# A change to a kernel

A Trainium2 kernel in raw Bass. Each change is traced through the code before it is run; then its result is given, and at the end why.

## The inputs

From the reference program:

~~~python
kernel_name = 'mk_hybrid_d4_jaxref_r8_e2a317'
~~~

The reference program's inputs, by name, type and shape:

~~~text
L0_attn_a_x: float32 [4, 512, 128]
L0_attn_a_rms1_w: float32 [128]
L0_attn_a_rms2_w: float32 [128]
L0_attn_a_in_proj_w: float32 [512, 128]
L0_attn_a_conv_w: float32 [256, 4]
L0_attn_a_conv_b: float32 [256]
L0_attn_a_x_proj_w: float32 [40, 256]
L0_attn_a_dt_proj_w: float32 [256, 8]
L0_attn_a_dt_proj_b: float32 [256]
L0_attn_a_A_log: float32 [256, 16]
L0_attn_a_D_skip: float32 [256]
L0_attn_a_out_proj_w: float32 [128, 256]
L0_attn_a_fc1_w: float32 [256, 128]
L0_attn_a_fc1_b: float32 [256]
L0_attn_a_fc2_w: float32 [256, 256]
L0_attn_a_fc2_b: float32 [256]
L0_attn_a_fc3_w: float32 [128, 256]
L0_attn_a_fc3_b: float32 [128]
L0_attn_b_Wq: float32 [128, 128]
L0_attn_b_bq: float32 [128]
L0_attn_b_Wk: float32 [128, 128]
L0_attn_b_bk: float32 [128]
L0_attn_b_Wv: float32 [128, 128]
L0_attn_b_bv: float32 [128]
L0_attn_b_Wo: float32 [128, 128]
L0_attn_b_bo: float32 [128]
L0_ffn_weight: float32 [128, 128]
L0_ffn_alpha: float32 [1]
L0_ffn_bias: float32 [128]
L1_attn_a_Wq: float32 [128, 128]
L1_attn_a_Wk: float32 [128, 128]
L1_attn_a_Wv: float32 [128, 128]
L1_attn_a_Wo: float32 [128, 128]
L1_attn_a_bo: float32 [128]
L1_attn_b_Wq: float32 [16, 128, 64]
L1_attn_b_Wk: float32 [16, 128, 64]
L1_attn_b_Wv: float32 [16, 128, 64]
L1_attn_b_Wp: float32 [1024, 128]
L1_attn_b_bp: float32 [128]
L1_ffn_k0: bool [256, 512]
L1_ffn_k1: bool [512, 512]
L1_ffn_k2: bool [512, 128]
L1_ffn_s0: float32 []
L1_ffn_s1: float32 []
L1_ffn_s2: float32 []
L2_attn_a_WQ: float32 [128, 128]
L2_attn_a_WK: float32 [128, 128]
L2_attn_a_WV: float32 [128, 128]
L2_attn_b_Wq: float32 [128, 128]
L2_attn_b_bq: float32 [128]
L2_attn_b_Wk: float32 [128, 128]
L2_attn_b_bk: float32 [128]
L2_attn_b_Wv: float32 [128, 128]
L2_attn_b_bv: float32 [128]
L2_attn_b_Wo: float32 [128, 128]
L2_attn_b_bo: float32 [128]
L2_ffn_gate_w: float32 [128, 8]
L2_ffn_gate_b: float32 [8]
L2_ffn_w1: float32 [8, 128, 512]
L2_ffn_b1: float32 [8, 512]
L2_ffn_w2: float32 [8, 512, 128]
L2_ffn_b2: float32 [8, 128]
L3_attn_a_norm_w: float32 [128]
L3_attn_a_norm_b: float32 [128]
L3_attn_a_W_in: float32 [128, 512]
L3_attn_a_conv_w: float32 [256, 4]
L3_attn_a_conv_b: float32 [256]
L3_attn_a_x_proj_w: float32 [256, 33]
L3_attn_a_dt_w: float32 [256]
L3_attn_a_dt_b: float32 [256]
L3_attn_a_A_log: float32 [256, 16]
L3_attn_a_D: float32 [256]
L3_attn_a_W_out: float32 [256, 128]
L3_attn_b_Wq: float32 [128, 128]
L3_attn_b_bq: float32 [128]
L3_attn_b_Wk: float32 [128, 128]
L3_attn_b_bk: float32 [128]
L3_attn_b_Wv: float32 [128, 128]
L3_attn_b_bv: float32 [128]
L3_attn_b_W1: float32 [128, 128]
L3_attn_b_b1: float32 [128]
L3_attn_b_W2: float32 [128, 16]
L3_attn_b_b2: float32 [16]
L3_ffn_w_gate: int32 [384, 128]
L3_ffn_w_up: int32 [384, 128]
L3_ffn_w_down: int32 [128, 384]
~~~

## The kernel

This version passes the check below. Parts that the changes do not touch are left out, as marked.

~~~python
from contextlib import ExitStack
import concourse.bass as bass
from concourse import mybir
P = 128
BATCH = 4
T = 512
NB = 2
H = 16
DH = P // H
KT = T // P
DI = 2 * P
NS = 16
# ... lines 13 to 30 left out
    def w(self, name, a=0, n=None):
        rows, c0, width = self.cols[name]
        return self.weights[0:rows, c0 + a:c0 + a + (width - a if n is None else n)]
class Stage:
    def __init__(self, g, name):
        self.g, self.nc, self.name, self.sems = g, g.nc, name, []
    def __enter__(self):
        self.ctx, self.sem_ctx = ExitStack(), ExitStack()
        self.to_clear = self.g.spent
        return self
    def __exit__(self, *error):
        self.ctx.close()
        self.g.spent_ctx.close()
        self.g.spent, self.g.spent_ctx = self.sems, self.sem_ctx
    def sem(self, name):
        s = self.sem_ctx.enter_context(self.nc.semaphore(f"{self.name}_{name}"))
        self.sems.append(s)
        return s
    def sb(self, name, shape, dt=F32):
        return self.ctx.enter_context(self.nc.sbuf_tensor(f"{self.name}_{name}", shape, dt))
    def clear_spent(self, sp):
        for s in self.to_clear:
            sp.sem_clear(s)
def bcast(ap, dim, n):
    a = [list(x) for x in ap.ap]
    a.insert(dim, [0, n])
    return bass.AP(tensor=ap.tensor, offset=ap.offset, ap=a)
def widen(col, n):
    return bass.AP(tensor=col.tensor, offset=col.offset, ap=[list(col.ap[0]), [0, n]])
def load_exp_ln(nc):
    nc.scalar.add_instruction(mybir.InstLoadActFuncSet(name=nc.get_next_instruction_name(), act_func_set_id=EXP_LN_SET, engine=mybir.EngineType.Activation))
class Norm:
    def __init__(self, st, mean_bank, var_bank, out=None):
        self.g, self.mb, self.vb = st.g, mean_bank, var_bank
# ... lines 65 to 71 stand in the diff
        self.log = st.sem("ln_log")
        self.rstd = st.sem("ln_rstd")
        self.done = st.sem("ln_done")
# ... lines 75 to 81 stand in the diff
    def scalar(self, act):
        g = self.g
# ... lines 84 to 90 stand in the diff
            act.wait_ge(self.log, b + 1)
            act.activation(self.sq[:, b, :], self.sq[:, b, :], ACT.Exp, scale=-0.5).then_inc(self.rstd, 1)
# ... lines 93 to 103 stand in the diff
        n = g.weights.shape[1]
        cut = 8
        step = -(-n // cut)
        bools = st.sb("bools", [P, boold.shape[1]], U8)
        ints = st.sb("ints", [P, intd.shape[1]], I32)
        absum = st.sb("absum", [P, 1])
        thr = st.sb("thr", [P, 2])
        low = st.sb("low", [P, P])
        loaded, bools_in, ints_in = st.sem("loaded"), st.sem("bools_in"), st.sem("ints_in")
        summed, total, thr_ready, steps = st.sem("summed"), st.sem("total"), st.sem("thr_ready"), st.sem("steps")
        a_ready, taps = st.sem("a_ready"), st.sem("taps")
        with nc.Block() as block:
            @block.sync
            def _(sp):
                for c in range(cut):
                    a, z = c * step, min(n, (c + 1) * step)
                    sp.dma_start(g.weights[:, a:z], wd[:, a:z]).then_inc(loaded, 16)
                sp.dma_start(bools[:, :], boold).then_inc(bools_in, 16)
                sp.dma_start(ints[:, :], intd).then_inc(ints_in, 16)
            @block.vector
            def _(dve):
                dve.wait_ge(loaded, 16 * cut)
                dve.tensor_reduce(absum[:, :], g.w("f0_w"), AX.X, ALU.add, apply_absolute_value=True).then_inc(summed, 1)
                dve.wait_ge(total, 1)
                dve.tensor_scalar(thr[:, 0:1], g.ps[:, 0, 0:1], 1.0 / P, 0.7, ALU.mult, ALU.mult).then_inc(thr_ready, 1)
                dve.wait_ge(thr_ready, 1)
                dve.tensor_scalar(thr[:, 1:2], thr[:, 0:1], -1.0, None, ALU.mult).then_inc(thr_ready, 1)
                dve.wait_ge(thr_ready, 2)
                dve.tensor_scalar(low[:, :], g.w("f0_w"), thr[:, 1:2], None, ALU.is_lt).then_inc(steps, 1)
                dve.tensor_scalar(g.tern[:, :], g.w("f0_w"), thr[:, 0:1], None, ALU.is_gt).then_inc(steps, 1)
                dve.wait_ge(steps, 2)
                dve.tensor_tensor(g.tern[:, :], g.tern[:, :], low[:, :], ALU.subtract).then_inc(steps, 1)
                dve.wait_ge(steps, 3)
                dve.tensor_scalar(g.tern[:, :], g.tern[:, :], g.w("f0_alpha"), None, ALU.mult).then_inc(steps, 1)
# ... lines 138 to 140 left out
                dve.tensor_tensor(g.conn[:, 0:FF], bools[:, 0:FF], g.conn[:, 0:FF], ALU.subtract).then_inc(steps, 1)
                dve.wait_ge(steps, 6)
                dve.tensor_scalar(g.conn[:, 0:FF], g.conn[:, 0:FF], 2.0, None, ALU.mult).then_inc(steps, 1)
                dve.tensor_scalar(g.conn[:, FF:], g.conn[:, FF:], 2.0, 1.0, ALU.mult, ALU.subtract).then_inc(steps, 1)
# ... lines 145 to 151 left out
            def _(pe):
                pe.wait_ge(summed, 1)
                pe.matmul(g.ps[:, 0, 0:1], g.w("mean_mat"), absum[:, :], start=True, stop=True).then_inc(total, 1)
# ... lines 155 to 167 left out
def load_x(g, x_dram, i):
    with Stage(g, "load") as st:
        landed = st.sem("landed")
        with g.nc.Block() as block:
            @block.sync
            def _(sp):
                st.clear_spent(sp)
                sp.sem_clear(g.stored)
                sp.dma_start(g.xs[:, :, :], x_dram[bass.ds(i * NB, NB), :, :].rearrange("b p t -> p b t")).then_inc(landed, 16)
                sp.wait_ge(landed, 16)
def store_x(g, out_dram, i):
    with Stage(g, "store") as st:
        with g.nc.Block() as block:
            @block.sync
            def _(sp):
                st.clear_spent(sp)
                sp.dma_start(out_dram[bass.ds(i * NB, NB), :, :].rearrange("b p t -> p b t"), g.xs[:, :, :]).then_inc(g.stored, 16)
                sp.wait_ge(g.stored, 16)
def ternary_ffn(g, name):
    with Stage(g, name) as st:
        ln = Norm(st, (0, 1), (2, 3))
        out_ready, added = st.sem("out_ready"), st.sem("added")
        with g.nc.Block() as block:
# ... lines 191 to 194 left out
            def _(pe):
                ln.tensor(pe)
                for b in range(NB):
                    pe.wait_ge(ln.done, b + 1)
                    pe.matmul(g.ps[:, 4 + b, :], g.tern[:, :], g.xn[:, b, :], start=True, stop=True).then_inc(out_ready, 1)
# ... lines 200 to 203 left out
            def _(dve):
                ln.vector(dve)
                for b in range(NB):
                    dve.wait_ge(out_ready, b + 1)
                    dve.scalar_tensor_tensor(out=g.xs[:, b, :], in0=g.ps[:, 4 + b, :], scalar=g.w("f0_b"), in1=g.xs[:, b, :],
                                             op0=ALU.add, op1=ALU.add).then_inc(added, 1)
def connection_ffn(g, name):
    w0, w1, w2 = g.conn[:, 0:FF], g.conn[:, FF:FF + FT * FF], g.conn[:, FF + FT * FF:]
    with Stage(g, name) as st:
        ln = Norm(st, (0, 4), (1, 5))
        h = st.sb("h", [P, NB, FT, T])
        hidden, relu, out_ready, added = st.sem("hidden"), st.sem("relu"), st.sem("out_ready"), st.sem("added")
        with g.nc.Block() as block:
# ... lines 217 to 220 left out
            def _(pe):
                ln.tensor(pe)
                for b in range(NB):
                    pe.wait_ge(ln.done, b + 1)
                    for f in range(FT):
                        mm = pe.matmul(g.ps[:, 4 * b + f, :], w0[:, f * P:(f + 1) * P], g.xn[:, b, :], start=True, stop=True)
# ... lines 227 to 247 left out
            def _(dve):
                ln.vector(dve)
                for b in range(NB):
                    dve.wait_ge(out_ready, b + 1)
                    dve.scalar_tensor_tensor(out=g.xs[:, b, :], in0=g.ps[:, 4 * b, :], scalar=g.w("f1_s", 2, 1), in1=g.xs[:, b, :],
                                             op0=ALU.mult, op1=ALU.add).then_inc(added, 1)
def gated_ffn(g, name):
    NH = HID // P
    wg, wu, wd = g.gated[:, 0:HID], g.gated[:, HID:2 * HID], g.gated[:, 2 * HID:]
    with Stage(g, name) as st:
        ln = Norm(st, (0, 4), (1, 5))
# ... lines 259 to 261 left out
        with g.nc.Block() as block:
# ... lines 263 to 266 left out
            def _(pe):
                ln.tensor(pe)
                for b in range(NB):
                    pe.wait_ge(ln.done, b + 1)
                    for f in range(NH):
                        mm = pe.matmul(g.ps[:, 4 * b + f, :], wg[:, f * P:(f + 1) * P], g.xn[:, b, :], start=True, stop=True)
                    mm.then_inc(gate_ready, 1)
                for b in range(NB):
                    pe.wait_ge(half, b + 1)
                    for f in range(NH):
                        mm = pe.matmul(g.ps[:, 4 * b + f, :], wu[:, f * P:(f + 1) * P], g.xn[:, b, :], start=True, stop=True)
# ... lines 278 to 290 left out
            def _(dve):
# ... lines 292 to 301 left out
                for b in range(NB):
                    dve.wait_ge(out_ready, b + 1)
                    dve.tensor_tensor(g.xs[:, b, :], g.xs[:, b, :], g.ps[:, 4 * b + 3, :], ALU.add).then_inc(added, 1)
def expert_ffn(g, name):
    NT = NB * KT
    with Stage(g, name) as st:
        ln = Norm(st, (4, 5), (6, 7))
# ... lines 309 to 325 left out
        with g.nc.Block() as block:
# ... lines 327 to 334 left out
            def _(pe):
                ln.tensor(pe)
                for b in range(NB):
                    pe.wait_ge(ln.done, b + 1)
                    for t in range(KT):
                        mm = pe.matmul(gate[:, b * KT + t, :], g.xn[:, b, t * P:(t + 1) * P], g.w("e2_gw"), start=True, stop=True)
                mm.then_inc(gate_ready, 1)
                def hidden_products(n):
# ... lines 343 to 345 left out
                    for f in range(FT):
# ... lines 347 to 350 left out
                        pe.matmul(g.ps[:, f, :], w1[:, e, f * P:(f + 1) * P], g.xn[:, b, :], start=True, stop=True).then_inc(hidden, 1)
# ... lines 352 to 421 left out
            def _(pool):
                pool.wait_ge(ln.done, NB)
                for n in range(steps):
# ... lines 425 to 428 left out
                    pool.tensor_tensor(g.xs[:, b, :], g.xs[:, b, :], part[:, n % 2, :], ALU.add).then_inc(added, 1)
def single_head_attention(g, name):
    scale = P ** -0.5
    with Stage(g, name) as st:
        ln = Norm(st, (0, 1), (2, 3))
# ... lines 434 to 447 left out
        with g.nc.Block() as block:
# ... lines 449 to 452 left out
            def _(pe):
                ln.tensor(pe)
                for b in range(NB):
                    at = 4 - 4 * b
                    pe.wait_ge(ln.done, b + 1)
                    pe.matmul(g.ps[:, at, :], g.w("s2_wq"), g.xn[:, b, :], start=True, stop=True).then_inc(proj, 1)
                    pe.matmul(g.ps[:, at + 1, :], g.w("s2_wk"), g.xn[:, b, :], start=True, stop=True).then_inc(proj, 1)
                    for t in range(KT):
                        mm = pe.matmul(g.ps[:, at + 2, t * P:(t + 1) * P], g.xn[:, b, t * P:(t + 1) * P], g.w("s2_wv"), start=True, stop=True)
# ... lines 462 to 513 left out
            def _(dve):
# ... lines 515 to 537 left out
                for b in range(NB):
                    dve.wait_ge(out_ready, (b + 1) * KT)
                    dve.tensor_tensor(g.xs[:, b, :], g.xs[:, b, :], g.ps[:, 4 + b, :], ALU.add).then_inc(added, 1)
def linear_attention(g, name):
    NT = NB * KT
    with Stage(g, name) as st:
        ln = Norm(st, (0, 1), (2, 3))
# ... lines 545 to 560 left out
        with g.nc.Block() as block:
# ... lines 562 to 565 left out
            def _(pe):
                ln.tensor(pe)
                for b in range(NB):
                    pe.wait_ge(ln.done, b + 1)
# ... lines 570 to 572 left out
                    pe.matmul(g.ps[:, 4, :], g.w("l1_wq"), g.xn[:, b, :], start=True, stop=True)
                    pe.matmul(g.ps[:, 5, :], g.w("l1_wk"), g.xn[:, b, :], start=True, stop=True)
                    for t in range(KT):
                        pe.matmul(g.ps[:, 6, t * P:(t + 1) * P], g.xn[:, b, t * P:(t + 1) * P], g.w("l1_wk"), start=True, stop=True)
                        mm = pe.matmul(g.ps[:, 7, t * P:(t + 1) * P], g.xn[:, b, t * P:(t + 1) * P], g.w("l1_wv"), start=True, stop=True)
# ... lines 578 to 648 left out
            def _(dve):
# ... lines 650 to 689 left out
                for b in range(NB):
                    dve.wait_ge(out_ready, b + 1)
                    dve.scalar_tensor_tensor(out=g.xs[:, b, :], in0=g.ps[:, b, :], scalar=g.w("l1_bo"), in1=g.xs[:, b, :],
                                             op0=ALU.add, op1=ALU.add).then_inc(added, 1)
def mamba(g, name, w, variant):
# ... lines 695 to 705 left out
    st = Stage(g, name)
    with st:
        ln = Norm(st, (0, 1), (2, 3))
# ... lines 709 to 717 left out
        hs = st.sb("hs", [P, 3, 2, T])
        hc = st.sb("hc", [P, 3, 2, T])
        dbc = st.sb("dbc", [KP, NB, T])
        rest = st.sb("rest", [64, T])
        bc = st.sb("bc", [96, NB, T], BF16)
        y = st.sb("y", [P, NB, 2, T])
        inv_var, again, again_log, again_r, x_mid, x_in, pads = (
            st.sem(n) for n in ("inv_var", "again", "again_log", "again_r", "x_mid", "x_in", "pads"))
        conv, conv_half, conv_tanh, u_ready, z, z_tanh, gate_ready = (
            st.sem(n) for n in ("conv", "conv_half", "conv_tanh", "u_ready", "z", "z_tanh", "gate_ready"))
        xp, xp_in, cut_step, split, dtp, dt_pos, dt_abs, dt_exp, dt_log, dt_sum, dt_ready, dt_ready1 = (
            st.sem(n) for n in ("xp", "xp_in", "cut_step", "split", "dtp", "dt_pos", "dt_abs", "dt_exp", "dt_log", "dt_sum", "dt_ready", "dt_ready1"))
        cleared, decay, b_row, c_row, b_in, c_in, input_ready, scanned, weighed, weighed_pool, summed = (
            st.sem(n) for n in ("cleared", "decay", "b_row", "c_row", "b_in", "c_in", "input_ready", "scanned", "weighed", "weighed_pool", "summed"))
        y_steps, y_ready, out_ready, added, resid = (st.sem(n) for n in ("y_steps", "y_ready", "out_ready", "added", "resid"))
        rms_sq, rms_ms, rms_log, rms_r, rms_out, mlp_h, mlp_in = (
            st.sem(n) for n in ("rms_sq", "rms_ms", "rms_log", "rms_r", "rms_out", "mlp_h", "mlp_in"))
        def decay_banks(n):
            at = DECAY + 2 * (n % 2)
            return g.ps[:, at:at + 2, :]
        def wait_weighed(engine, n):
            if on_pool(n):
                engine.wait_ge(weighed_pool, by_pool(n))
            else:
                engine.wait_ge(weighed, by_dve(n))
        with g.nc.Block() as block:
            @block.sync
            def _(sp):
                st.clear_spent(sp)
            @block.tensor
            def _(pe):
                ln.tensor(pe)
                def convolve(b, f):
# ... lines 751 to 758 stand in the diff
                def project_z(b):
                    if b == 1:
                        pe.wait_ge(again, NB)
                    for f in range(2):
                        mm = pe.matmul(g.ps[:, GATE[b] + f, :], g.w(w + "_in", (2 + f) * P, P), xin[:, b, 3:3 + T], start=True, stop=True)
                    mm.then_inc(z, 1)
                def project_x(b):
                    pe.wait_ge(u_ready, 2 * b + 2)
                    if b == 1:
                        pe.wait_ge(gate_ready, 2)
                    for k in range(2):
                        mm = pe.matmul(g.ps[0:KP, XP[b], :], g.w(w + "_xp", k * KP, KP), u[:, b, k, :], start=(k == 0), stop=(k == 1))
                    mm.then_inc(xp, 1)
                def project_dt(b):
                    pe.wait_ge(xp_in, b + 1)
                    for k in range(2):
                        wt = g.w(w + "_dtw", k * P, P)[96:KP, :]
                        pe.matmul(g.ps[:, DT[b][k], :], wt, dbc[96:KP, b, :], start=True, stop=True).then_inc(dtp, 1)
                def spread_b(n):
                    if n >= 1:
                        pe.wait_ge(b_in, n)
                    if n % NS == 0:
                        pe.wait_ge(split, n // NS + 1)
                    pe.matmul(g.ps[:, B_ROW, :], widen(g.cb[0:96, 384 + n % NS:385 + n % NS], P), bc[:, n // NS, :], start=True, stop=True).then_inc(b_row, 1)
                def spread_c(n):
                    if n >= 1:
                        if on_pool(n - 1):
                            pe.wait_ge(c_in, by_pool(n - 1))
                        else:
                            pe.wait_ge(weighed, by_dve(n - 1))
                    if n % NS == 0:
                        pe.wait_ge(split, n // NS + 1)
                    pe.matmul(g.ps[:, C_ROW, :], widen(g.cb[0:96, 400 + n % NS:401 + n % NS], P), bc[:, n // NS, :], start=True, stop=True).then_inc(c_row, 1)
# ... lines 792 to 818 left out
                        spread_b(n + 2)
                    if n + 1 < steps:
                        spread_c(n + 1)
                    add_state(n)
                for b in range(NB):
                    pe.wait_ge(y_ready, b + 1)
                    if b == 0:
                        pe.wait_ge(scanned, steps)
                    for k in range(2):
                        mm = pe.matmul(g.ps[:, 4 + b, :], g.w(w + "_out", k * P, P), y[:, b, k, :], start=(k == 0), stop=(k == 1))
                    mm.then_inc(out_ready, 1)
                if variant == 0:
                    for b in range(NB):
                        pe.wait_ge(rms_sq, b + 1)
                        pe.matmul(g.ps[:, b, :], g.w("mean_mat"), ln.sq[:, b, :], start=True, stop=True).then_inc(rms_ms, 1)
                    for b in range(NB):
                        pe.wait_ge(rms_out, b + 1)
                        pe.wait_ge(rms_log, NB)
                        for f in range(2):
                            mm = pe.matmul(g.ps[:, 2 * b + f, :], g.w("m0_fc1", f * P, P), y[:, b, 0, :], start=True, stop=True)
                        mm.then_inc(mlp_h, 1)
                    for b in range(NB):
                        pe.wait_ge(mlp_in, 2 * b + 2)
                        for f in range(2):
                            for k in range(2):
                                mm = pe.matmul(g.ps[:, 2 * b + f, :], g.w("m0_fc2", k * 2 * P + f * P, P), u[:, b, k, :], start=(k == 0), stop=(k == 1))
                        mm.then_inc(mlp_h, 1)
                    for b in range(NB):
                        pe.wait_ge(mlp_in, 2 * NB + 2 * b + 2)
                        for k in range(2):
                            mm = pe.matmul(g.ps[:, 6 + b, :], g.w("m0_fc3", k * P, P), du[:, b, k, :], start=(k == 0), stop=(k == 1))
                        mm.then_inc(mlp_h, 1)
            @block.scalar
            def _(act):
# ... lines 853 to 859 stand in the diff
                    act.wait_ge(ln.log, b + 1)
                    act.activation(y[:, b, 1, :], ln.sq[:, b, :], ACT.Exp, scale=-1.0).then_inc(inv_var, 1)
                    act.activation(y[:, b, 0, :], ln.sq[:, b, :], ACT.Exp, scale=-0.5).then_inc(ln.rstd, 1)
                for b in range(NB):
                    act.wait_ge(again, b + 1)
                    act.activation(y[:, b, 1, :], y[:, b, 1, :], ACT.Ln, bias=g.w(eps)).then_inc(again_log, 1)
                    act.wait_ge(again_log, b + 1)
                    act.activation(y[:, b, 1, :], y[:, b, 1, :], ACT.Exp, scale=-0.5).then_inc(again_r, 1)
                def tanh_u(b, f):
                    act.wait_ge(conv_half, 2 * b + f + 1)
                    act.activation(u[:, b, f, :], half[:, b, f, :], ACT.Tanh).then_inc(conv_tanh, 1)
                def tanh_z(b):
                    act.wait_ge(z, b + 1)
                    act.activation(gate[:, b, :, :], g.ps[:, GATE[b]:GATE[b] + 2, :], ACT.Tanh, scale=0.5).then_inc(z_tanh, 1)
                def take_x(b):
                    act.wait_ge(xp, b + 1)
                    act.activation(dbc[:, b, :], g.ps[0:KP, XP[b], :], ACT.Copy).then_inc(xp_in, 1)
                def dt_magnitude(b):
                    for k in range(2):
                        act.wait_ge(dt_pos, 2 * b + k + 1)
                        act.activation(du[:, b, k, :], g.ps[:, DT[b][k], :], ACT.Abs, bias=g.w(w + "_dtb", k, 1)).then_inc(dt_abs, 1)
                    act.wait_ge(dt_abs, 2 * b + 2)
                    act.activation(du[:, b, :, :], du[:, b, :, :], ACT.Exp, scale=-1.0).then_inc(dt_exp, 1)
                def dt_soft(b):
                    act.wait_ge(dt_exp, b + 1)
                    load_exp_ln(g.nc)
                    act.activation(du[:, b, :, :], du[:, b, :, :], ACT.Ln, bias=1.0).then_inc(dt_log, 1)
                def decays(n):
                    b, s = n // NS, n % NS
                    if n >= 2:
                        act.wait_ge(scanned, n - 1)
                    act.wait_ge(dt_sum, b + 1)
                    for k in range(2):
                        ins = act.activation(decay_banks(n)[:, k, 1:], dt[:, b, k, 1:], ACT.Exp, scale=g.A[:, variant, k * NS + s:k * NS + s + 1])
# ... lines 894 to 929 left out
                if variant == 0:
                    for b in range(NB):
                        act.wait_ge(added, b + 1)
                        act.activation(ln.sq[:, b, :], ln.xc[:, b, :], ACT.Square).then_inc(rms_sq, 1)
                    for b in range(NB):
                        act.wait_ge(rms_ms, b + 1)
                        act.activation(ln.sq[:, b, :], g.ps[:, b, :], ACT.Ln, bias=g.w("eps6")).then_inc(rms_log, 1)
                        act.wait_ge(rms_log, b + 1)
                        act.activation(ln.sq[:, b, :], ln.sq[:, b, :], ACT.Exp, scale=-0.5).then_inc(rms_r, 1)
# ... lines 939 to 944 left out
            def _(pool):
# ... lines 946 to 953 left out
                    if n >= 3:
                        pool.wait_ge(scanned, n - 2)
                    pool.tensor_tensor(db[:, n % 3, :, :], du[:, b, :, :], bcast(bs[:, n % 3, :], 1, 2), ALU.mult).then_inc(input_ready, 1)
                def weigh(n):
                    pool.wait_ge(scanned, n + 1)
                    pool.wait_ge(c_in, by_pool(n))
                    if n >= 3:
                        pool.wait_ge(summed, n - 2)
                    pool.tensor_tensor(hc[:, n % 3, :, :], hs[:, n % 3, :, :], bcast(cs[:, by_pool(n) % 2, :], 1, 2), ALU.mult).then_inc(weighed_pool, 1)
                def split_rows(b):
                    pool.wait_ge(xp_in, b + 1)
                    pool.wait_ge(split, b)
                    pool.tensor_copy(bc[:, b, :], dbc[0:96, b, :]).then_inc(cut_step, 1)
                    pool.wait_ge(cut_step, 4 * b + 1)
                    pool.tensor_tensor(rest[:, :], dbc[0:64, b, :], bc[0:64, b, :], ALU.subtract).then_inc(cut_step, 1)
                    pool.wait_ge(cut_step, 4 * b + 2)
                    pool.tensor_copy(bc[0:64, b, :], rest[:, :]).then_inc(cut_step, 1)
                    pool.wait_ge(cut_step, 4 * b + 3)
                    pool.tensor_tensor(rest[0:32, :], rest[0:32, :], bc[0:32, b, :], ALU.subtract).then_inc(cut_step, 1)
                    pool.wait_ge(cut_step, 4 * b + 4)
                    pool.tensor_copy(bc[0:32, b, :], rest[0:32, :]).then_inc(split, 1)
                for n in range(steps):
                    make_input(n)
                    if n == 6:
                        split_rows(1)
                    if n == 10:
                        pool.wait_ge(dt_sum, NB)
                        pool.wait_ge(u_ready, 2 * NB)
                        pool.tensor_tensor(du[:, 1, :, :], dt[:, 1, :, :], u[:, 1, :, :], ALU.mult).then_inc(dt_ready1, 1)
                    if n >= 2 and on_pool(n - 2):
                        weigh(n - 2)
                for n in range(steps - 2, steps):
                    if on_pool(n):
                        weigh(n)
# ... lines 988 to 1000 stand in the diff
                    dst = xin[:, b, 3:3 + T]
                    ins = dve.scalar_tensor_tensor(out=dst, in0=g.xn[:, b, :], scalar=g.w(scale_of), in1=y[:, b, 1, :], op0=ALU.mult, op1=ALU.mult)
                    if variant == 0:
                        ins.then_inc(x_in, 1)
                    else:
                        ins.then_inc(x_mid, 1)
                        dve.wait_ge(x_mid, b + 1)
                        dve.tensor_scalar(dst, dst, g.w("m3_nb"), None, ALU.add).then_inc(x_in, 1)
                def halve(b, f):
                    dve.wait_ge(conv, 2 * b + f + 1)
                    dve.tensor_scalar(half[:, b, f, :], g.ps[:, CONV[b] + f, :], g.w(w + "_cb", f, 1), 0.5, ALU.add, ALU.mult).then_inc(conv_half, 1)
                def make_u(b, f):
                    dve.wait_ge(conv_tanh, 2 * b + f + 1)
                    dve.scalar_tensor_tensor(out=u[:, b, f, :], in0=u[:, b, f, :], scalar=1.0, in1=half[:, b, f, :],
                                             op0=ALU.add, op1=ALU.mult).then_inc(u_ready, 1)
                def make_gate(b):
                    dve.wait_ge(z_tanh, b + 1)
                    dve.scalar_tensor_tensor(out=gate[:, b, :, :], in0=gate[:, b, :, :], scalar=1.0, in1=g.ps[:, GATE[b]:GATE[b] + 2, :],
                                             op0=ALU.add, op1=ALU.mult).then_inc(gate_ready, 1)
                def split_rows(b):
                    dve.wait_ge(xp_in, b + 1)
                    dve.tensor_copy(bc[:, b, :], dbc[0:96, b, :]).then_inc(cut_step, 1)
                    dve.wait_ge(cut_step, 4 * b + 1)
                    dve.tensor_tensor(rest[:, :], dbc[0:64, b, :], bc[0:64, b, :], ALU.subtract).then_inc(cut_step, 1)
                    dve.wait_ge(cut_step, 4 * b + 2)
                    dve.tensor_copy(bc[0:64, b, :], rest[:, :]).then_inc(cut_step, 1)
                    dve.wait_ge(cut_step, 4 * b + 3)
                    dve.tensor_tensor(rest[0:32, :], rest[0:32, :], bc[0:32, b, :], ALU.subtract).then_inc(cut_step, 1)
                    dve.wait_ge(cut_step, 4 * b + 4)
                    dve.tensor_copy(bc[0:32, b, :], rest[0:32, :]).then_inc(split, 1)
                def dt_positive(b):
                    for k in range(2):
                        dve.wait_ge(dtp, 2 * b + k + 1)
                        dve.tensor_scalar(dt[:, b, k, :], g.ps[:, DT[b][k], :], g.w(w + "_dtb", k, 1), 0.0, ALU.add, ALU.max).then_inc(dt_pos, 1)
# ... lines 1035 to 1085 left out
                if variant == 0:
                    for b in range(NB):
                        dve.wait_ge(out_ready, b + 1)
                        dve.tensor_tensor(ln.xc[:, b, :], g.xn[:, b, :], g.ps[:, 4 + b, :], ALU.add).then_inc(added, 1)
                    for b in range(NB):
                        dve.wait_ge(rms_r, b + 1)
                        dve.wait_ge(added, NB)
                        dve.scalar_tensor_tensor(out=y[:, b, 0, :], in0=ln.xc[:, b, :], scalar=g.w("m0_rms2"), in1=ln.sq[:, b, :],
                                                 op0=ALU.mult, op1=ALU.mult).then_inc(rms_out, 1)
                        dve.tensor_tensor(g.xs[:, b, :], g.xs[:, b, :], ln.xc[:, b, :], ALU.add).then_inc(resid, 1)
                    for b in range(NB):
                        dve.wait_ge(mlp_h, 2 * NB + b + 1)
                        dve.wait_ge(resid, NB)
                        dve.scalar_tensor_tensor(out=g.xs[:, b, :], in0=g.ps[:, 6 + b, :], scalar=g.w("m0_fc3b"), in1=g.xs[:, b, :],
                                                 op0=ALU.add, op1=ALU.add).then_inc(resid, 1)
                else:
                    for b in range(NB):
                        dve.wait_ge(out_ready, b + 1)
                        dve.tensor_tensor(ln.sq[:, b, :], g.xn[:, b, :], g.ps[:, 4 + b, :], ALU.add).then_inc(added, 1)
                        dve.wait_ge(added, b + 1)
                        dve.tensor_tensor(g.xs[:, b, :], g.xs[:, b, :], ln.sq[:, b, :], ALU.add).then_inc(resid, 1)
Q_PART = (0, 0, 0, 1, 1, 2)
K_PART = (0, 1, 2, 0, 1, 0)
ROWS = len(Q_PART) * DH
Q_ORDER = sorted(range(len(Q_PART)), key=lambda j: Q_PART[j])
K_ORDER = sorted(range(len(K_PART)), key=lambda j: K_PART[j])
def narrow_attention(g, name, w, causal, scale):
    LEAD = 33 if causal else 28
    LAG = 4 if causal else 3
    UN = NB * 4
    SLOTS = 8 * UN
    TURN = 16 + LAG + 1
    PARTS = 3
    LOADS = 16 * 4
    SENDS = 16 * len(Q_PART)
    AHEAD = 2
    HALF = P // 2
    ONES_PAIR = 1.0 + 0x3F80 / 2.0 ** 23
    with Stage(g, name) as st:
        ln = Norm(st, (0, 1), (2, 3))
        qs_fill = st.sb("qs", [P, NB, H // 2, T // 2])
        ks_fill = st.sb("ks", [P, NB, H // 2, T // 2])
        qs = qs_fill[:, :, :, :].rearrange("p b c t -> p (b c t)").bitcast(BF16).rearrange("p (b c t) -> p b c t", b=NB, c=H // 2)
        ks = ks_fill[:, :, :, :].rearrange("p b c t -> p (b c t)").bitcast(BF16).rearrange("p (b c t) -> p b c t", b=NB, c=H // 2)
        cut = st.sb("cut", [P, NB, PARTS, 2, T], BF16)
        v = st.sb("v", [P, NB, KT, P])
        vpad = st.sb("vpad", [P, NB, KT, H, 32])
        pt = st.sb("pt", [P, 3, 4, T])
        mx = st.sb("mx", [P, UN, 16])
        mt = st.sb("mt", [16, 2, P])
        mcut = st.sb("mcut", [16, 2, 2, P], BF16)
        inv = st.sb("inv", [P, KT, 8])
        acc, val = ln.xc, (ln.xc, ln.sq)
        att = g.xn[:, 0, :].rearrange("p (t n x) -> p t n x", n=8, x=16)
        def at(c):
            return ln.sq[:, c, :] if c < 2 else v[:, c - 2, :, :].rearrange("p t c -> p (t c)")
        proj, proj_in, v_in, zero, ones_put, vpad_ready, att_zero = (
            st.sem(n) for n in ("proj", "proj_in", "v_in", "zero", "ones_put", "vpad_ready", "att_zero"))
        cut_dve, rest_dve, cut_pool, rest_pool = (st.sem(n) for n in ("cut_dve", "rest_dve", "cut_pool", "rest_pool"))
        filled, first_q, first_k, more_q, more_k, sent, stacked, first_k_in = (
            st.sem(n) for n in ("filled", "first_q", "first_k", "more_q", "more_k", "sent", "stacked", "first_k_in"))
        top, top_in, m_hi, m_rest, m_lo, m_rows = (st.sem(n) for n in ("top", "top_in", "m_hi", "m_rest", "m_lo", "m_rows"))
        max_in = st.sem("max_in")
        score, prob, masked, pv, copied, inverse, scaled, at_ready, added = (
            st.sem(n) for n in ("score", "prob", "masked", "pv", "copied", "inverse", "scaled", "at_ready", "added"))
        unmasked = st.sb("unmasked", [P, 3, T], BF16)
        def span(t):
            return (t + 1) * P if causal else T
        def tops_before(s):
            return min(17 * UN, LEAD + -(-17 * s // 8))
        def first(k):
            return k * P if causal else 0
        def send(q, b, x, j, i0, n, landed):
            part = (Q_PART, K_PART)[x][j]
            dst = g.stack_dram[b, x, i0:i0 + n, :, :, j, :, :].rearrange("i r f c t -> (i r f) (c t)")
            q.dma_start(dst, cut[32 * i0:32 * (i0 + n), b, part, x, :]).then_inc(landed, 16)
        def load(q, u, x, landed):
# ... lines 1163 to 1166 left out
        with g.nc.Block() as block:
# ... lines 1168 to 1206 left out
            def _(pe):
                ln.tensor(pe)
                for b in range(NB):
                    pe.wait_ge(ln.done, b + 1)
                    qb, kb, vb = ((0, 1, 2), (3, 6, 7))[b]
                    pe.matmul(g.ps[:, qb, :], g.w(w + "_wq"), g.xn[:, b, :], start=True, stop=True)
                    pe.matmul(g.ps[:, kb, :], g.w(w + "_wk"), g.xn[:, b, :], start=True, stop=True).then_inc(proj, 1)
                    for t in range(KT):
                        mm = pe.matmul(g.ps[:, vb, t * P:(t + 1) * P], g.xn[:, b, t * P:(t + 1) * P], g.w(w + "_wv"), start=True, stop=True)
# ... lines 1216 to 1334 left out
            def _(pool):
# ... lines 1336 to 1345 left out
                pool.memset(g.xn[:, 0, :], 0.0).then_inc(att_zero, 1)
# ... lines 1347 to 1352 left out
                for part in range(PARTS):
                    pool.tensor_copy(cut[:, 1, part, :, :], val[1][:, :, :]).then_inc(cut_pool, 1)
                    if part < PARTS - 1:
                        pool.wait_ge(cut_pool, part + 1)
                        pool.tensor_tensor(val[1][:, :, :], val[1][:, :, :], cut[:, 1, part, :, :], ALU.subtract).then_inc(rest_pool, 1)
                        pool.wait_ge(rest_pool, part + 1)
                def cut_max(u):
# ... lines 1360 to 1364 left out
                    pool.tensor_tensor(mt[:, u % 2, :], mt[:, u % 2, :], mcut[:, u % 2, 0, :], ALU.subtract).then_inc(m_rest, 1)
# ... lines 1366 to 1384 left out
            def _(dve):
                ln.vector(dve)
                def take(b):
                    dve.wait_ge(proj, 2 * b + 1)
                    dve.wait_ge(ln.done, NB)
# ... lines 1390 to 1394 left out
                for part in range(PARTS):
                    dve.tensor_copy(cut[:, 0, part, :, :], val[0][:, :, :]).then_inc(cut_dve, 1)
                    if part < PARTS - 1:
                        dve.wait_ge(cut_dve, part + 1)
                        dve.tensor_tensor(val[0][:, :, :], val[0][:, :, :], cut[:, 0, part, :, :], ALU.subtract).then_inc(rest_dve, 1)
# ... lines 1400 to 1433 left out
                def output(e, b):
                    dve.wait_ge(top, e + 1)
                    dve.scalar_tensor_tensor(out=g.xs[:, b, :], in0=g.ps[:, 4 + e % 3, :], scalar=g.w(w + "_bo"), in1=g.xs[:, b, :],
# ... lines 1437 to 1458 left out
def wide_attention(g, name):
# ... lines 1460 to 1463 left out
    with Stage(g, name) as st:
        ln = Norm(st, (0, 2), (1, 3))
# ... lines 1466 to 1481 left out
        with g.nc.Block() as block:
# ... lines 1483 to 1486 left out
            def _(pe):
                ln.tensor(pe)
                def project(u, j):
# ... lines 1490 to 1493 left out
                    if j < 2:
                        pe.matmul(g.ps[:, SMALL, :], g.w("w1_w" + "kq"[j], p * P, P), g.xn[:, b, :], start=True, stop=True).then_inc(proj, 1)
                        return
                    for t in range(KT):
                        mm = pe.matmul(g.ps[:, SMALL, t * P:(t + 1) * P], g.xn[:, b, t * P:(t + 1) * P], g.w("w1_wv", p * P, P), start=True, stop=True)
# ... lines 1499 to 1543 left out
                pe.wait_ge(ln.done, NB)
# ... lines 1545 to 1613 left out
            def _(dve):
# ... lines 1615 to 1626 left out
                def output(b):
                    dve.wait_ge(out_ready, b + 1)
                    dve.scalar_tensor_tensor(out=g.xs[:, b, :], in0=g.ps[:, SMALL, :], scalar=g.w("w1_bp"), in1=g.xs[:, b, :],
# ... lines 1630 to 1650 left out
def relu_attention(g, name):
# ... lines 1652 to 1654 left out
    with Stage(g, name) as st:
        ln = Norm(st, (0, 1), (2, 3))
        xm = st.sb("xm", [P, NB, T])
        mean = st.sb("mean", [P, NB, 2])
# ... lines 1659 to 1681 left out
        norm_max, norm_inv, done, added = (st.sem(n) for n in ("norm_max", "norm_inv", "done", "added"))
        with g.nc.Block() as block:
# ... lines 1684 to 1687 left out
            def _(pe):
                ln.tensor(pe)
                def make_rows(x):
                    b, wt = x // 2, g.w(("r3_wq", "r3_wk")[x % 2]).rearrange("e (t c f) -> e t c f", c=4, f=DH)
                    pe.wait_ge(ln.done, b + 1)
                    if x >= 2:
                        pe.wait_ge(rows_in, x - 1)
                    for s in range(16):
                        for c in range(4):
                            dst = g.ps[32 * c:32 * c + 32, 4 + x % 2, :].rearrange("p (t s f) -> p t s f", s=16, f=DH)[:, :, s, :]
                            mm = pe.matmul(dst, g.xn[:, b, s:T:16], wt[:, :, c, :], start=True, stop=True, skip_group_check=True)
# ... lines 1699 to 1750 left out
                def finish(b):
# ... lines 1752 to 1755 left out
                    else:
                        pe.wait_ge(norm_max, b)
                        pe.wait_ge(done, b)
# ... lines 1759 to 1790 left out
            def _(act):
# ... lines 1792 to 1795 left out
                def square(x):
                    act.wait_ge(z_c, x + 1)
                    act.activation(qb[:, 0, x, :], z[:, x, :], ACT.Square, accum_out=sums[:, x, 1:2]).then_inc(z_sq, 1)
# ... lines 1799 to 1861 left out
            def _(dve):
                ln.vector(dve)
                def centre(b):
                    dve.wait_ge(ln.done, b + 1)
                    dve.tensor_reduce(mean[:, b, 0:1], g.xn[:, b, :], AX.X, ALU.add).then_inc(mean_sum, 1)
                    dve.wait_ge(mean_sum, b + 1)
                    dve.tensor_scalar(mean[:, b, 1:2], mean[:, b, 0:1], 1.0 / T, None, ALU.mult).then_inc(mean_in, 1)
                    dve.wait_ge(mean_in, b + 1)
                    dve.tensor_scalar(xm[:, b, :], g.xn[:, b, :], mean[:, b, 1:2], None, ALU.subtract).then_inc(xm_in, 1)
# ... lines 1871 to 1880 left out
                def centre_z(x):
# ... lines 1882 to 1884 left out
                    dve.tensor_scalar(z[:, x, :], z[:, x, :], sums[:, x, 2:3], None, ALU.subtract).then_inc(z_c, 1)
                centre(0)
                centre(1)
# ... lines 1888 to 1903 left out
                def split_q(b):
# ... lines 1905 to 1910 left out
                    dve.tensor_tensor(rest[64:128, :], src[64:128, :], zc[64:128, b, :], ALU.subtract).then_inc(rest1, 1)
# ... lines 1912 to 1914 left out
                    dve.tensor_tensor(rest[96:128, :], rest[96:128, :], zc[96:128, b, :], ALU.subtract).then_inc(rest2, 1)
# ... lines 1916 to 1922 left out
                def normalise(b):
# ... lines 1924 to 1926 left out
                    dve.tensor_scalar(ln.xc[:, 0, :], g.ps[:, 4, :], 1e-4, None, ALU.max).then_inc(norm_max, 1)
                    dve.wait_ge(norm_max, b + 1)
                    dve.reciprocal(ln.xc[:, 1, :], ln.xc[:, 0, :]).then_inc(norm_inv, 1)
                    dve.wait_ge(norm_inv, b + 1)
                    dve.wait_ge(natural, b + 1)
                    dve.tensor_tensor(ln.sq[:, b, :], g.ps[:, 5, :], ln.xc[:, 1, :], ALU.mult).then_inc(done, 1)
                    dve.wait_ge(done, b + 1)
                    dve.tensor_tensor(g.xs[:, b, :], g.xs[:, b, :], ln.sq[:, b, :], ALU.add).then_inc(added, 1)
# ... lines 1935 to 1955 left out
def network(nc, x_dram, wd, experts, boold, intd, out_dram, cols):
    ctx = ExitStack()
    with ctx:
# ... lines 1959 to 1968 left out
        g.xs = sb("xs", [P, NB, T])
        g.xn = sb("xn", [P, NB, T])
        g.ps = ctx.enter_context(nc.psum_tensor("ps", [P, 8, T], F32))
# ... lines 1972 to 1984 left out
                lambda: wide_attention(g, "L1b"),
                lambda: connection_ffn(g, "L1g"),
                lambda: single_head_attention(g, "L2a"),
                lambda: expert_ffn(g, "L2f"),
                lambda: narrow_attention(g, "L2b", "a2", True, DH ** -0.5),
                lambda: expert_ffn(g, "L2g"),
                lambda: mamba(g, "L3a", "m3", 1),
                lambda: gated_ffn(g, "L3f"),
                lambda: relu_attention(g, "L3b"),
                lambda: gated_ffn(g, "L3g"),
            ]
            for k in STAGES:
                layers[k]()
            store_x(g, out_dram, i)
        g.spent_ctx.close()
STAGES = range(16)
def _pack(inp):
    import numpy as np
    f = np.float32
    parts = []
    def put(name, a):
        parts.append((name, np.asarray(a)))
    def col(v):
        return np.asarray(v).reshape(-1, 128).T
    def tiles(m):
        m = np.asarray(m)
        return m.reshape(-1, 128, m.shape[1]).transpose(1, 0, 2).reshape(128, -1)
    def by_pairs(m):
        out = np.zeros((4, 2, 2, 8, 2, m.shape[1]), f)
        out[:, :, 0] = np.asarray(m).reshape(2, 2, 4, 8, -1).transpose(2, 1, 3, 0, 4)
        return out.reshape(128, -1)
    def over(v, n=128):
        v = np.asarray(v).reshape(1, -1)
        return np.broadcast_to(v, (n, v.shape[1]))
# ... lines 2019 to 2024 stand in the diff
    put("head_sum", (r[:, None] // 8 == r[None, :] // 8).astype(f))
    put("head_cum", ((r[:, None] % 8 == r[None, :] % 8) & (r[:, None] // 8 <= r[None, :] // 8)).astype(f))
    put("den_of", (r[:, None] == r[None, :] // 16 * 16 + 8).astype(f))
    put("tri_t", (r[:, None] <= r[None, :]).astype(f))
    put("tri", (r[None, :] <= r[:, None]).astype(f))
    put("causal_row", np.concatenate([np.zeros((128, 384), f), np.where(r[None, :] > r[:, None], f(-1e30), f(0))], 1))
    put("rank", over(np.arange(8, 0, -1).astype(f)))
    put("ones_pad", over((np.arange(32)[None, :] // 8 == np.arange(4)[:, None]).astype(f)))
    j = np.arange(32)
    put("head_of", (r[:, None] // 8 % 4 == j[None, :4]).astype(f))
    put("bf_consts", np.concatenate([
        eye,
        np.where(r[None, :] > r[:, None], f(-1e30), f(0)),
        np.where(r[:, None] > r[None, :], f(-1e30), f(0)),
        (r[:, None] % 32 == j[None, :]).astype(f),
        (r[:, None] % 32 == r[None, :] // 8).astype(f),
        np.ones((128, 128), f),
        ((r[:, None] % 32 == j[None, :16]) & (r[:, None] // 32 != 1)).astype(f)], 1))
    def mamba(p, q, in_w, conv_w, conv_b, xp, rank, dtw, dtb, alog, d, out_w):
        put(p + "_in", in_w)
        put(p + "_taps", over(np.asarray(conv_w).T.reshape(-1)))
        put(p + "_cb", col(conv_b))
        xp = np.asarray(xp)
        bc, dt = xp[:, rank:], xp[:, :rank]
        put(p + "_xp", tiles(np.concatenate([bc, bc, bc, dt], 1)))
        m = np.zeros((128, 256), f)
        m[96:96 + rank] = dtw
        put(p + "_dtw", m)
        put(p + "_dtb", col(dtb))
        put(p + "_alog", np.asarray(alog).reshape(2, 128, 16).transpose(1, 0, 2).reshape(128, 32))
        put(p + "_d", col(d))
        put(p + "_out", tiles(out_w))
    a = lambda n: np.asarray(inp[n])
# ... lines 2058 to 2112 left out
    put("r3_head", (np.arange(16)[:, None] == np.arange(128)[None, :] // 8).astype(f))
# ... lines 2114 to 2143 left out
~~~

## The check

Each version is built for the chip and then run in the instruction-level simulator with its race detector on. The run must end, and the outputs must be finite and agree with the reference within bounds. A version can fail by a data race, a semaphore race, a deadlock, NaN or inf, wrong values, a read of memory that it has not written, or a refusal by the build. The simulator fills memory that was never written with NaN and refuses most reads of bytes that still belong to an earlier tile.

## Change 1, to the kernel above

~~~diff
--- before.py
+++ after.py
@@ -65,7 +65,6 @@
         self.out = out if out is not None else st.g.xn
         self.xc = st.sb("ln_xc", [P, NB, T])
         self.sq = st.sb("ln_sq", [P, NB, T])
-        self.mean = st.sem("ln_mean")
         self.centred = st.sem("ln_centred")
         self.squared = st.sem("ln_squared")
         self.var = st.sem("ln_var")
@@ -75,7 +74,7 @@
     def tensor(self, pe):
         g = self.g
         for b in range(NB):
-            pe.matmul(g.ps[:, self.mb[b], :], g.w("mean_mat"), g.xs[:, b, :], start=True, stop=True).then_inc(self.mean, 1)
+            pe.matmul(g.ps[:, self.mb[b], :], g.w("centre"), g.xs[:, b, :], start=True, stop=True).then_inc(self.centred, 1)
         for b in range(NB):
             pe.wait_ge(self.squared, b + 1)
             pe.matmul(g.ps[:, self.vb[b], :], g.w("mean_mat"), self.sq[:, b, :], start=True, stop=True).then_inc(self.var, 1)
@@ -84,7 +83,7 @@
         load_exp_ln(g.nc)
         for b in range(NB):
             act.wait_ge(self.centred, b + 1)
-            act.activation(self.sq[:, b, :], self.xc[:, b, :], ACT.Square).then_inc(self.squared, 1)
+            act.activation(self.sq[:, b, :], g.ps[:, self.mb[b], :], ACT.Square).then_inc(self.squared, 1)
         for b in range(NB):
             act.wait_ge(self.var, b + 1)
             act.activation(self.sq[:, b, :], g.ps[:, self.vb[b], :], ACT.Ln, bias=g.w("eps5")).then_inc(self.log, 1)
@@ -93,11 +92,8 @@
     def vector(self, dve):
         g = self.g
         for b in range(NB):
-            dve.wait_ge(self.mean, b + 1)
-            dve.tensor_tensor(self.xc[:, b, :], g.xs[:, b, :], g.ps[:, self.mb[b], :], ALU.subtract).then_inc(self.centred, 1)
-        for b in range(NB):
             dve.wait_ge(self.rstd, b + 1)
-            dve.tensor_tensor(self.out[:, b, :], self.xc[:, b, :], self.sq[:, b, :], ALU.mult).then_inc(self.done, 1)
+            dve.tensor_tensor(self.out[:, b, :], g.ps[:, self.mb[b], :], self.sq[:, b, :], ALU.mult).then_inc(self.done, 1)
 def prepare(g, wd, boold, intd):
     nc = g.nc
     with Stage(g, "prep") as st:
@@ -751,8 +747,6 @@
                     pe.wait_ge(x_in, b + 1)
                     if b == 0 and f == 0:
                         pe.wait_ge(pads, 1)
-                    if b == 1:
-                        pe.wait_ge(ln.centred, NB)
                     for j in range(4):
                         mm = pe.matmul(g.ps[:, CONV[b] + f, :], g.w(w + "_taps", j * 2 * P + f * P, P), xin[:, b, j:j + T], start=(j == 0), stop=(j == 3))
                     mm.then_inc(conv, 1)
@@ -853,7 +847,7 @@
                 load_exp_ln(g.nc)
                 for b in range(NB):
                     act.wait_ge(ln.centred, b + 1)
-                    act.activation(ln.sq[:, b, :], ln.xc[:, b, :], ACT.Square).then_inc(ln.squared, 1)
+                    act.activation(ln.sq[:, b, :], g.ps[:, ln.mb[b], :], ACT.Square).then_inc(ln.squared, 1)
                 for b in range(NB):
                     act.wait_ge(ln.var, b + 1)
                     act.activation(ln.sq[:, b, :], g.ps[:, ln.vb[b], :], ACT.Ln, bias=g.w("eps5")).then_inc(ln.log, 1)
@@ -988,13 +982,10 @@
             @block.vector
             def _(dve):
                 for b in range(NB):
-                    dve.wait_ge(ln.mean, b + 1)
-                    dve.tensor_tensor(ln.xc[:, b, :], g.xs[:, b, :], g.ps[:, ln.mb[b], :], ALU.subtract).then_inc(ln.centred, 1)
-                for b in range(NB):
                     dve.wait_ge(inv_var, b + 1)
                     dve.tensor_tensor(y[:, b, 1, :], y[:, b, 1, :], g.ps[:, ln.vb[b], :], ALU.mult).then_inc(again, 1)
                     dve.wait_ge(ln.rstd, b + 1)
-                    dve.tensor_tensor(g.xn[:, b, :], ln.xc[:, b, :], y[:, b, 0, :], ALU.mult).then_inc(ln.done, 1)
+                    dve.tensor_tensor(g.xn[:, b, :], g.ps[:, ln.mb[b], :], y[:, b, 0, :], ALU.mult).then_inc(ln.done, 1)
                 for b in range(NB):
                     dve.wait_ge(again_r, b + 1)
                     dve.wait_ge(ln.done, b + 1)
@@ -2019,6 +2010,7 @@
     eye = np.eye(128, dtype=f)
     r = np.arange(128)
     put("mean_mat", np.full((128, 128), 1 / 128, f))
+    put("centre", (np.eye(128) - 1 / 128).astype(f))
     put("ident", eye)
     put("eps5", np.full((128, 1), 1e-5, f))
     put("eps6", np.full((128, 1), 1e-6, f))
~~~

### Trace

1. The diff, in order.
 - Hunk 1: semaphore `ln_mean` is dropped from `Norm`.
 - Hunk 2: the first PE product uses `g.w("centre")`, writes bank `mb[b]` and increments `centred`.
 - Hunk 3: ACT squares `g.ps[:, self.mb[b], :]` instead of `xc`.
 - Hunk 4: the DVE subtract and its wait on `mean` go; the final multiply reads bank `mb[b]`.
 - Hunk 5: in `mamba`, `convolve` loses `pe.wait_ge(ln.centred, NB)` for b == 1.
 - Hunks 6 and 7: `mamba`'s ACT square and DVE multiply read bank `ln.mb[b]`; its DVE subtract goes.
 - Hunk 8: `_pack` adds "centre", 128x128 fp32.

2. Values. `put("centre", (np.eye(128) - 1 / 128).astype(f))` is symmetric, so `lhsT.T @ xs` gives x minus the mean over the 128 partitions. That equals the old subtraction up to fp32 rounding. The name is put in `_pack`, and the weights land in `prepare` before any layer (`dve.wait_ge(loaded, 16 * cut)`). `n` grows by 128 columns, 512 bytes per partition; `step = -(-n // cut)` still covers it in eight loads. The SBUF total cannot be formed from the printed lines.

3. Operand legality. ACT reads PSUM fp32 and writes SBUF. The DVE multiply has one PSUM input, `g.ps[:, mb[b], :]`, and one SBUF input, `sq` or `y`. The Trainium skill's PSUM page allows at most one tensor input from PSUM for a VectorE instruction, and this keeps to it. Each output of 512 fp32 columns fills exactly one bank.

4. Semaphore counts. `centred` rises to 1 and 2, from PE only. ACT waits 1, 2, then raises `squared` to 1, 2; PE waits those and raises `var`; ACT raises `log`, then `rstd`; DVE waits `rstd` 1, 2 and raises `done` 1, 2. The first PE loop waits for nothing, so there is no cycle. DVE's read of bank `mb[b]` comes after PE's write through centred, squared, var, log, rstd. This direction is closed.

5. The other direction is the new one. Formerly bank `mb[b]` was free once the subtract finished, and both subtracts preceded every `done`: `done` 1 stood after the DVE's second subtract in the queue. Now bank `mb[1]` is live until `done` reaches 2. Question for each stage: does PE write bank `mb[1]` after waiting only for `done` >= 1?

6. `ternary_ffn`, banks (0,1),(2,3): products go to `4 + b`, not 0 or 1. Closed. `connection_ffn` and `gated_ffn`, means in (0,4): b = 0 writes banks from 0 after `done` >= 1, when bank 0 has been read; b = 1 writes from bank 4 after `done` >= 2. With `4 * b + f`, b = 0 stays below 4 if the tile count is at most 4, which the `4 * b` spacing implies. Closed.

7. `single_head_attention`, (0,1),(2,3): `at = 4 - 4 * b` gives 4, 5, 6 for b = 0 and 0, 1, 2 for b = 1, the latter after `done` >= 2. Closed. `linear_attention` writes 4 to 7 in its printed projections; lines 570 to 572 are left out. `relu_attention` starts with banks `4 + x % 2`, clear of 0 and 1.

8. `expert_ffn`, means in (4,5): the `gate` product for b = 0 runs after `done` >= 1, but the bank of `gate` is in left-out lines. It stays open. `wide_attention`'s waits in `project` are left out too.

9. `mamba`. The removed wait: `convolve(1, f)` still waits `x_in` >= 2. The second `x_in` write, or the `x_mid` before it, follows `dve.wait_ge(ln.done, b + 1)` with b = 1, so both reads of banks 0 and 1 are complete. For b = 0, `x_in` 1 implies only `done` >= 1 complete; `CONV[0]` is in left-out lines. The old guard on b == 1 suggests that only `CONV[1]` overlapped the mean banks, yet the values are unseen. The removed wait itself is harmless.

10. Among the old `xc` consumers, `mamba` variant 0 writes `ln.xc` in `added` before squaring it; `relu_attention` writes `ln.xc[:, 0, :]` before the reciprocal. No printed reader needs the old contents.

11. `narrow_attention`: `ln = Norm(st, (0, 1), (2, 3))`, so `mb[1]` = bank 1. PE runs, contiguously as printed:
 `pe.wait_ge(ln.done, b + 1)`, `qb, kb, vb = ((0, 1, 2), (3, 6, 7))[b]`, `pe.matmul(g.ps[:, qb, :], ...)`, `pe.matmul(g.ps[:, kb, :], ...)`.
 Trip b = 0: wait `done` >= 1, write bank 0, then bank 1, then bank 2. Bank 0 was read by the multiply that raised `done` to 1, so it is free. Bank 2 was read by ACT's first log, also earlier. Bank 1 is different.

12. Who still needs bank 1? DVE trip b = 1: `dve.wait_ge(self.rstd, 2)`, then `tensor_tensor(self.out[:, 1, :], g.ps[:, 1, :], self.sq[:, 1, :], ALU.mult)` raises `done` to 2. `rstd` 2 comes from ACT, after its log and exp for b = 1. PE's write of bank 1 waits only for `done` 1. No semaphore links that write with the DVE read in either direction: the read does not wait for `proj`, and the write does not wait for `done` 2. In the old code this read was of `xc` in SBUF, with bank 1's last read ordered by the subtract, `squared` and `rstd`.

13. Consequence: PE writes bank 1 while DVE may be reading it, or before. The PSUM page states that TensorE write and VectorE read on one bank and quadrant at once raise a collision; earlier, K projections replace the centred values of batch 1. Either way the accesses are unordered, on every schedule. The stage runs as `L2b` in the printed layer list.

14. Weighing: the certain fault is the unordered pair on bank 1 in `narrow_attention`, which a race detector should report. Wrong values could follow from the same overwrite but rank below the report. The open items in `expert_ffn` and `mamba` would be the same kind. A space refusal has only 512 bytes of growth to support it. The forecast is a data race.

Verdict before the run: it fails with a data race (chance of passing: 4 in 100).

### Result

The version failed with a data race.

~~~text
PsumBankConflict: PSUM bank conflict (core 0): DVE READ(ps) and the earlier PE WRITE(ps) both use PSUM bank 1, partitions 0-31, and nothing orders them: the earlier instruction is PE instruction #195 and engine DVE is only synchronized with PE instructions through #193.
Prior Instruction I-1554 :  PE Matmult out=[dt.float32@ps_set+512:[[4096, 128], [1, 512]]] in=[dt.float32@xn_set:[[1024, 128], [1, 512]], dt.float32@weights_set+8361:[[15793, 128], [1, 128]]] start_tensor_calc=True stop_tensor_calc=True tile_size=(128, 128) tile_position=(0, 0)  update:S[L0b_proj]++1
Current Instruction I-2607 : DVE TensorTensor wait:S[L0b_ln_rstd]>=2 out=[dt.float32@xn_set+512:[[1024, 128], [1, 512]]] in=[dt.float32@ps_set+512:[[4096, 128], [1, 512]], dt.float32@L0b_ln_sq_set+512:[[1024, 128], [1, 512]]] op=AluOpType.mult  update:S[L0b_ln_done]++1
~~~

## Trying a fix

Steps 11 and 12 found it: PE #195, the K product raising `L0b_proj`, and the DVE read awaiting `L0b_ln_rstd` >= 2 share bank 1 (`ps_set+512`). PE needs `done` 2 first. `expert_ffn` may risk the same, through banks named in left-out lines.

~~~diff
--- before.py
+++ after.py
@@ -332,5 +332,5 @@
                 ln.tensor(pe)
                 for b in range(NB):
-                    pe.wait_ge(ln.done, b + 1)
+                    pe.wait_ge(ln.done, NB)
                     for t in range(KT):
                         mm = pe.matmul(gate[:, b * KT + t, :], g.xn[:, b, t * P:(t + 1) * P], g.w("e2_gw"), start=True, stop=True)
@@ -1202,4 +1202,5 @@
                     qb, kb, vb = ((0, 1, 2), (3, 6, 7))[b]
                     pe.matmul(g.ps[:, qb, :], g.w(w + "_wq"), g.xn[:, b, :], start=True, stop=True)
+                    pe.wait_ge(ln.done, NB)
                     pe.matmul(g.ps[:, kb, :], g.w(w + "_wk"), g.xn[:, b, :], start=True, stop=True).then_inc(proj, 1)
                     for t in range(KT):
@@ -1478,4 +1479,5 @@
             def _(pe):
                 ln.tensor(pe)
+                pe.wait_ge(ln.done, NB)
                 def project(u, j):
                     b, p = u // PAIRS, u % PAIRS
~~~

Each added wait follows `ln.tensor(pe)`, which has already issued both variance products, so `done` can reach 2 without further PE work and no cycle forms. The K product of batch 0 then follows the last read of bank 1. No count or space total changes. The remaining risk is a second reuse of a mean bank in left-out lines, perhaps in `mamba`, or a numerical bound; a pass is likely. Chance of passing: 83 in 100.

The patched version passed the check.

The run confirms the wait before K; the patched version was not run on a chip. That wait cures the fault and gives up the overlap of the first K product with the second multiply; for batch 1 it repeats `done` 2. The waits in `expert_ffn` and `wide_attention` were not tested alone; the one in `expert_ffn` rests on left-out lines and may order more than needed, and the one in `wide_attention` only repeats the `pe.wait_ge(ln.done, NB)` that PE already has there. Change 1 stays whole.

## Why change 1 failed

A matmul may reuse a bank on the same quadrant only when it is ordered after the last reader there, for instance by that reader's own count or by a count that follows it. Before the change that reader was the DVE subtract, and PE's own wait for `squared` >= 2 came after `centred` 2, so K was safe. A chip could give wrong values too (not run): K could replace the centred values before they are read, or collide with the read, as step 13 says.

The trace in hindsight. The forecast was right. Steps 11 and 12 decided it.

Step 9 is false in "`x_in` 1 implies only `done` >= 1 complete". In `mamba` the `x_in` loop stands after the whole loop that issues both `ln.done` multiplies, on the DVE's in-order queue, so the multiply for `done` 2 precedes the first `x_in`.

Steps 7, 8 and 9 left places open on left-out lines. The patched version leaves `linear_attention` and `mamba` as they were, and neither failed in the simulator. `expert_ffn` and `wide_attention` got waits, so its pass does not show whether they needed them.

To carry over. When a value that was copied from PSUM to SBUF is instead read in place, its bank stays live until the last reader: for every stage using the helper, check that every later access to that bank by another engine is ordered after that reader, by its own count or by one that follows it (here `done` 2; `done` 1 is not enough).
